# A change to a kernel

A Trainium2 kernel in Tile for eight cores. Each change is traced through the code before it is run; then its result is given, and at the end why.

## The inputs

From the reference program:

~~~python
kernel_name = 'mk_decoder_preln_d1_seqx_r4_4657a9'
~~~

The reference program's inputs, by name, type and shape, before any split over the cores:

~~~text
x: bfloat16 [8, 256, 512]
ctx_2048: bfloat16 [8, 256, 512]
L0_attn_in_proj_w: bfloat16 [10272, 512]
L0_attn_conv_w: bfloat16 [6144, 1, 4]
L0_attn_conv_b: bfloat16 [6144]
L0_attn_dt_bias: bfloat16 [32]
L0_attn_A_log: bfloat16 [32]
L0_attn_D: bfloat16 [32]
L0_attn_norm_w: bfloat16 [4096]
L0_attn_out_proj_w: bfloat16 [512, 4096]
L0_ffn_gate_up_proj: bfloat16 [4, 512, 1024]
L0_ffn_down_proj: bfloat16 [4, 512, 512]
~~~

## The kernel

This version passes the check below.

~~~python
import numpy as np
from contextlib import ExitStack
import concourse.bass as bass
import concourse.tile as tile
from concourse import mybir
from concourse.libnrt import ArmIdentity, logical_to_physical_core_id
from concourse.replica_groups import get_dma_mask_from_physical
ALL = ("core_a", "core_b", "hbm")
F32 = mybir.dt.float32
BF = mybir.dt.bfloat16
ACT = mybir.ActivationFunctionType
OP = mybir.AluOpType
AX = mybir.AxisListType
def input_shard_spec():
    return {"x": (ALL, None, None), "ctx_2048": (ALL, None, None)}
def _consts():
    ident = np.eye(128, dtype=np.float32)
    U = np.triu(np.ones((128, 128), np.float32))
    am = np.zeros((128, 128), np.float32)
    bm = np.zeros((128, 128), np.float32)
    for k in range(32):
        for i in range(4):
            am[96 + k, 4 * k + i] = 2.0 ** (30 * i)
            bm[96 + k, 4 * k + i] = -(2.0 ** (-14 - 30 * i))
        bm[96 + k, : 4 * k] = -(2.0**20)
    P = np.zeros((128, 128), np.float32)
    for tok in range(128):
        P[tok, (tok % 4) * 32 + tok // 4] = 1
    sel = np.zeros((128, 32), np.float32)
    for k in range(96):
        sel[k, k % 32] = 1
    bo = np.kron(np.eye(4), np.ones((32, 32))).astype(np.float32)
    mm = np.zeros((128, 4, 4), np.float32)
    for i in range(80):
        if i % 64 < 16:
            mm[i, (i % 64) // 4, i % 4] = 1
    return np.concatenate([ident, U, np.ones((128, 128), np.float32), bm, P, sel, bo, mm.reshape(128, 16), am], 1)
def kernel(tc, ins, outs):
    nc = tc.nc
    out = outs[0]
    x, ctx = ins["x"], ins["ctx_2048"]
    w_in, conv_w, conv_b = ins["L0_attn_in_proj_w"], ins["L0_attn_conv_w"], ins["L0_attn_conv_b"]
    w_out = ins["L0_attn_out_proj_w"]
    gup, dwn = ins["L0_ffn_gate_up_proj"], ins["L0_ffn_down_proj"]
    cnp = _consts()
    CW = cnp.shape[1]
    cd = nc.inline_tensor(cnp.astype(mybir.dt.np(BF)), name="kconst")
    V, S, G, T = nc.vector, nc.scalar, nc.gpsimd, nc.tensor
    with ExitStack() as st:
        cp = st.enter_context(tc.sbuf_pool(name="const", bufs=1))
        ps = st.enter_context(tc.psum_pool(name="ps", bufs=1))
        def bank(tag, bufs, shape, dt=F32, name=None):
            return ps.tile(shape, dt, name=name or tag, tag=tag, bufs=bufs)
        ET = mybir.EngineType
        st.enter_context(tc.manual_schedule(engines={ET.SP, ET.PE, ET.DVE, ET.Activation, ET.Pool}))
        def load_w(r0, R):
            w = wp.tile([128, 4, R], BF, name="w%d" % R, tag="w%d" % R, bufs=(1 if R == 32 else NW))
            nc.sync.dma_start_transpose(out=w[:], in_=w_in[r0 : r0 + R, :])
            return w
        NW = 8
        x_sb = cp.tile([128, 2, 512], BF, name="x_sb")
        S.dma_start(out=x_sb[:], in_=x[0].rearrange("(t p) e -> p t e", p=128))
        cst = cp.tile([128, CW], BF, name="cst")
        S.dma_start(out=cst[:], in_=cd[:, :])
        prm = cp.tile([48, 768], BF, name="prm")
        G.memset(prm[:, 640:768], 0.0)
        rows = cp.tile([128, 96], BF, name="rows")
        ctx_sb = cp.tile([128, 2, 512], BF, name="ctx_sb")
        cz = cp.tile([128, 8, 512], BF, name="cz")
        G.memset(cz[:], 0.0)
        wk = st.enter_context(tc.sbuf_pool(name="wk", bufs=1))
        wp = st.enter_context(tc.sbuf_pool(name="wst", bufs=1))
        wdt = load_w(10240, 32)
        nc.sync.dma_start(out=prm[:, 0:512], in_=conv_w.rearrange("(j p) o k -> j (p o k)", p=128))
        nc.sync.dma_start(out=prm[:, 512:640], in_=conv_b.rearrange("(j p) -> j p", p=128))
        nc.sync.dma_start(out=prm[0:32, 640:768], in_=ins["L0_attn_norm_w"].rearrange("(j p) -> j p", p=128))
        wbc = [load_w(8192, 512)]
        for i, n in enumerate(["L0_attn_dt_bias", "L0_attn_A_log", "L0_attn_D"]):
            nc.sync.dma_start(out=rows[:, 32 * i : 32 * i + 32], in_=ins[n][:].partition_broadcast(128))
        wbc += [load_w(8192 + 512 * i, 512) for i in range(1, 4)]
        wX, wZ, Wo = [], [], []
        for i in range(8):
            wX.append(load_w(4096 + 512 * i, 512))
            wZ.append(load_w(512 * i, 512))
            if i in (0, 2, 4, 7):
                j = min(i // 2, 3)
                wo = wp.tile([128, 8, 512], BF, name="wo", tag="wo", bufs=3)
                Wo.append(wo)
                nc.sync.dma_start_transpose(out=wo[:], in_=w_out[:, 1024 * j : 1024 * j + 1024])
            if i == 1:
                nc.sync.dma_start(out=ctx_sb[:], in_=ctx[0].rearrange("(t p) e -> p t e", p=128))
                for j in range(4):
                    nc.sync.dma_start(out=cz[32 * j : 32 * j + 32].rearrange("p (t j) e -> p t j e", t=2)[:, :, j, :],
                                      in_=ctx[0].rearrange("(t j p) e -> j p t e", t=2, j=4)[j])
        gu, dn = [], []
        for hf in range(2):
            for e in range(4):
                w = wp.tile([128, 4, 512], BF, name="wgu", tag="w512", bufs=NW)
                nc.sync.dma_start(out=w[:], in_=gup[e].rearrange("(k p) f -> p k f", p=128)[:, :, 512 * hf : 512 * hf + 512])
                gu.append(w)
        for q in range(2):
            w = wp.tile([128, 8, 512], BF, name="wo", tag="wo", bufs=3)
            for e in range(2):
                nc.sync.dma_start(out=w[:, 4 * e : 4 * e + 4, :], in_=dwn[2 * q + e].rearrange("(k p) f -> p k f", p=128))
                dn.append(w[:, 4 * e : 4 * e + 4, :])
        ident = cst[:, 0:128]
        Ub = cst[:, 128:384]
        ones_bf = cst[:, 256:384]
        bmask = cst[:, 384:512]
        perm = cst[:, 512:640]
        sel = cst[:, 640:672]
        bones = cst[:, 672:800]
        mm = cst[:, 800:816].rearrange("p (j m) -> p j m", j=4)
        amask = cst[:, 816:944]
        S.preload_act_table_set("natural_log_exp_and_others")
        mhalf = cp.tile([128, 2], F32, name="mhalf")
        V.memset(mhalf[:], -0.5)
        wmt = cp.tile([128, 512], BF, name="wmt")
        V.memset(wmt[:], 0.001)
        xnT = cp.tile([128, 4, 256], BF, name="xnT")
        prT = cp.tile([128, 6, 48], F32, name="prT")
        ndt = cp.tile([128, 2, 32], F32, name="ndt")
        c96 = cp.tile([128, 384], BF, name="c96")
        selm = cp.tile([128, 32, 128], BF, name="selm")
        ctxT = cp.tile([128, 4, 8, 33], BF, name="ctxT")
        mxr = cp.tile([128, 16], BF, name="mxr")
        neg = cp.tile([16, 128], BF, name="neg")
        kmx = cp.tile([128, 2], F32, name="kmx")
        P = [cp.tile([128, 4, 512], BF, name="P%d" % i) for i in range(2)]
        rf = cp.tile([128, 96], F32, name="rf")
        x1 = [cp.tile([128, 512], F32, name="x1_%d" % t) for t in range(2)]
        x2 = [cp.tile([128, 512], F32, name="x2_%d" % t) for t in range(2)]
        qn = [cp.tile([128, 512], BF, name="qn%d" % t) for t in range(2)]
        flag = cp.tile([1, 2], mybir.dt.int32, name="flag")
        GE = (ET.PE, ET.DVE, ET.Activation)
        SC = float(1.0 / np.sqrt(np.float32(32.0)))
        pa = st.enter_context(tc.sbuf_pool(name="pa", bufs=1))
        BC = pa.tile([128, 16, 256], BF, name="BC")
        CBm = pa.tile([128, 8, 384], BF, name="CBm")
        def stats(src, mv, sp):
            stt = sp.tile([128, 6], F32, name="lnst", tag="lnst", bufs=2)
            V.bn_stats(stt[:], src)
            V.bn_aggr(mv, stt[:])
        def rsq(var, n, mul, eps, sp):
            tmp = sp.tile([128, n], F32, name="rst%d" % n, tag="rst%d" % n, bufs=2)
            rs = sp.tile([128, n], F32, name="rsv%d" % n, tag="rsv%d" % n, bufs=2)
            V.tensor_scalar(tmp[:], var, mul, eps, OP.mult, OP.add)
            G.tensor_tensor(rs[:], tmp[:], mhalf[:, 0:n], OP.pow)
            return rs
        def warm(n):
            d = bank("a", 3, [128, 512], name="warm")
            for _ in range(n):
                T.matmul(d[:], wmt[:, 0:128], wmt[:], start=True, stop=True)
        zps = []
        for i in range(4):
            zp = pa.tile([128, 2, 260], BF, name="zp%d" % i)
            G.memset(zp[:, :, 0:4], 0.0)
            zps.append(zp)
        xn = pa.tile([128, 2, 512], BF, name="xn")
        mv = pa.tile([128, 2, 2], F32, name="l1mv")
        for t in range(2):
            stats(x_sb[:, t, :], mv[:, t, :], pa)
        rs = rsq(mv[:, :, 1], 2, 1.0, 1e-5, pa)
        warm(6)
        Uf = pa.tile([128, 256], F32, name="Uf")
        V.tensor_copy(Uf[:], Ub)
        for t in range(2):
            V.tensor_scalar(xn[:, t, :], x_sb[:, t, :], mv[:, t, 0:1], rs[:, t : t + 1], OP.subtract, OP.mult)
        tpp = bank("b", 3, [128, 6, 48], BF)
        for k in range(4):
            T.transpose(tpp[:, k, :], prm[:, 0:512].rearrange("j (p k) -> j p k", k=4)[:, :, k], ident[0:48, 0:48])
        T.transpose(tpp[:, 4, :], prm[:, 512:640], ident[0:48, 0:48])
        T.transpose(tpp[:, 5, :], prm[:, 640:768], ident[0:48, 0:48])
        warm(5)
        for t in range(2):
            tp = bank("c", 2, [128, 4, 128], BF)
            for k in range(4):
                T.transpose(tp[:, k, :], xn[:, t, 128 * k : 128 * k + 128], ident)
            if t == 0:
                V.tensor_copy(xnT[:, :, 0:128], tp[:])
            else:
                V.tensor_copy(xnT[:, :, 128:256], tp[:])
        V.tensor_copy(prT[:], tpp[:])
        V.tensor_copy(rf[:], rows[:])
        f = lambda n, sh: pa.tile(sh, F32, name=n, bufs=1)
        eA = f("eA", [128, 32])
        S.activation(eA[:], rf[:, 32:64], ACT.Exp)
        def diag(blk, n):
            dg = pa.tile([128, n, 128], BF, name="dg", tag="dg%d" % n, bufs=4)
            G.affine_select(out=dg[:], in_=prT[:, 0:n, blk : blk + 1].to_broadcast([128, n, 128]),
                            compare_op=OP.is_equal, fill=0.0, base=0, pattern=[[0, n], [-1, 128]], channel_multiplier=1)
            return dg
        def mk_DI(g):
            d = pa.tile([128, 4, 128], BF, name="DIg", tag="DIg", bufs=L + 1)
            for i in range(4):
                h = 4 * g + i
                G.affine_select(out=d[:, i, :], in_=rf[:, 64 + h : 65 + h].to_broadcast([128, 128]),
                                compare_op=OP.is_equal, fill=0.0, base=0, pattern=[[-1, 128]], channel_multiplier=1)
            return d
        def mk_sel(q):
            G.tensor_copy(selm[0:96, 8 * q : 8 * q + 8], sel[0:96, 8 * q : 8 * q + 8, None].to_broadcast([96, 8, 128]))
            G.tensor_copy(selm[96:128, 8 * q : 8 * q + 8], amask[96:128, None, :].to_broadcast([32, 8, 128]))
        dps = bank("c", 2, [128, 2, 32])
        for t in range(2):
            for k in range(4):
                T.matmul(dps[:, t, :], xnT[:, k, 128 * t : 128 * t + 128], wdt[:, k, :], start=(k == 0), stop=(k == 3))
        v = f("v", [128, 2, 32])
        V.tensor_tensor(v[:], dps[:], rf[:, None, 0:32].to_broadcast([128, 2, 32]), OP.add)
        av_ = f("av", [128, 2, 32])
        V.scalar_tensor_tensor(av_[:], v[:], -1.0, v[:], OP.mult, OP.max)
        ev = f("ev", [128, 2, 32])
        S.activation(ev[:], av_[:], ACT.Exp, scale=-1.0)
        lg = f("lg1", [128, 2, 32])
        S.activation(lg[:], ev[:], ACT.Ln, bias=1.0)
        dt_f = f("dtf", [128, 2, 32])
        V.scalar_tensor_tensor(dt_f[:], v[:], 0.0, lg[:], OP.max, OP.add)
        dcl = f("dcl", [128, 2, 32])
        V.tensor_scalar(dcl[:], dt_f[:], 1e-37, None, OP.max)
        ldt = f("ldt", [128, 2, 32])
        S.activation(ldt[:], dcl[:], ACT.Ln)
        a3 = f("a3", [128, 2, 3, 32])
        for t in range(2):
            V.scalar_tensor_tensor(a3[:, t], dt_f[:, t : t + 1, :].to_broadcast([128, 3, 32]), -1.0,
                                   eA[:, None, :].to_broadcast([128, 3, 32]), OP.mult, OP.mult)
        def cums():
            cc = bank("c", 2, [128, 2, 32])
            T.matmul(cc[:, 0, :], Uf[:, 0:128], a3[:, 0, 0, :], start=True, stop=True)
            T.matmul(cc[:, 1, :], Uf[:, 0:128], a3[:, 1, 0, :], start=True, stop=False)
            T.matmul(cc[:, 1, :], Uf[:, 128:256], a3[:, 0, 0, :], start=False, stop=True)
            cr = bank("c", 2, [96, 256])
            a3m = a3[:].rearrange("p t r h -> p t (r h)")
            T.matmul(cr[:], a3m[:, 0, :], Uf[:], start=True, stop=False)
            T.matmul(cr[:, 128:256], a3m[:, 1, :], Uf[:, 0:128], start=False, stop=True)
            V.tensor_tensor(ndt[:], ldt[:], cc[:], OP.subtract)
            H = pa.tile([96, 256], BF, name="cH", bufs=1)
            V.tensor_copy(H[:], cr[:])
            R1 = pa.tile([96, 256], F32, name="cR1", bufs=1)
            V.tensor_tensor(R1[:], cr[:], H[:], OP.subtract)
            V.tensor_copy(c96[0:32, 0:256], H[0:32, :])
            M1 = pa.tile([96, 256], BF, name="cM1", bufs=1)
            V.tensor_copy(M1[:], R1[:])
            V.tensor_tensor(R1[:], R1[:], M1[:], OP.subtract)
            V.tensor_copy(c96[32:64, 0:256], M1[32:64, :])
            V.tensor_copy(c96[64:96, 0:256], R1[64:96, :])
            V.tensor_copy(c96[0:96, 256:384], c96[0:96, 128:256])
        L = 3
        zi = [0]
        def proj(w, pr):
            p = bank("a", 3, [128, 2, 256])
            for b in range(2):
                c0 = (2 * pr + b) * 128
                for k in range(4):
                    T.matmul(p[:, b, :], w[:, k, c0 : c0 + 128], xnT[:, k, :], start=(k == 0), stop=(k == 3))
            return p
        def zpad(p):
            zp = zps[zi[0] % 4]
            zi[0] += 1
            S.copy(zp[:, :, 4:260], p[:])
            return zp
        def dconv(zp, blk0):
            acc = pa.tile([128, 2, 256], BF, name="cacc", tag="cacc", bufs=2)
            for b in range(2):
                blk = blk0 + b
                V.tensor_scalar(acc[:, b, :], zp[:, b, 4:260], prT[:, 3, blk : blk + 1], prT[:, 4, blk : blk + 1], OP.mult, OP.add)
            for k in (2, 1, 0):
                for b in range(2):
                    blk = blk0 + b
                    V.scalar_tensor_tensor(acc[:, b, :], zp[:, b, k + 1 : k + 257], prT[:, k, blk : blk + 1], acc[:, b, :], OP.mult, OP.add)
            return acc
        def bc_pe(i, zp, dgs):
            cv = bank("b", 3, [128, 2, 256])
            for b in range(2):
                for k in range(4):
                    T.matmul(cv[:, b, :], dgs[b][:, k, :], zp[:, b, k + 1 : k + 257], start=(k == 0), stop=(k == 3))
            return cv
        def bc_pe_silu(i, cv):
            for b in range(2):
                blk = 2 * i + b
                S.activation(BC[:, blk, :], cv[:, b, :], ACT.Silu, bias=prT[:, 4, 32 + blk : 33 + blk])
        def x_pe(zp, dgs):
            cv = bank("b", 3, [128, 2, 2, 128], name="xcv")
            for b in range(2):
                for t in range(2):
                    for k in range(4):
                        T.matmul(cv[:, t, b, :], zp[:, b, 128 * t + k + 1 : 128 * t + k + 129], dgs[b][:, k, :], start=(k == 0), stop=False)
                    T.matmul(cv[:, t, b, :], ones_bf, dgs[b][:, 4, :], start=False, stop=True)
            return cv
        def x_tr(acc):
            cv = bank("b", 3, [128, 2, 2, 128], BF, name="xtr")
            for b in range(2):
                for t in range(2):
                    T.transpose(cv[:, t, b, :], acc[:, b, 128 * t : 128 * t + 128], ident)
            return cv
        Xs, zs, Ds, Es, ys, hs = {}, {}, {}, {}, {}, {}
        def bc_exp(g, t):
            h0 = 4 * g
            E = Es[g, t] = pa.tile([128, 4, 128 + 128 * t], BF, name="E%d" % t, tag="E%d" % t, bufs=2 + t)
            if t == 0:
                bc = bank("a", 3, [128, 4, 128])
                for i in range(4):
                    T.matmul(bc[:, i, :], selm[:, h0 + i, :], c96[:, 0:128], start=True, stop=True)
                for i in range(4):
                    S.activation(E[:, i, :], bc[:, i, :], ACT.Exp, bias=ndt[:, 0, h0 + i : h0 + i + 1])
                return
            for j in range(2):
                bc = bank("a", 3, [128, 2, 256])
                for i in range(2):
                    T.matmul(bc[:, i, :], selm[:, h0 + 2 * j + i, :], c96[:, 128:384], start=True, stop=True)
                for i in range(2):
                    h = h0 + 2 * j + i
                    for s in range(2):
                        S.activation(E[:, 2 * j + i, 128 * s : 128 * s + 128], bc[:, i, 128 * s : 128 * s + 128], ACT.Exp, bias=ndt[:, s, h : h + 1])
        def emul(g, t):
            E, g0 = Es[g, t], 4 * (g % 2)
            if t == 0:
                V.tensor_tensor(E[:], E[:], CBm[:, g0 : g0 + 4, 0:128], OP.mult)
                V.tensor_tensor(E[:], E[:], Ds[g][:], OP.add)
                return
            for j in range(2):
                V.tensor_tensor(E[:, 2 * j : 2 * j + 2, :], E[:, 2 * j : 2 * j + 2, :], CBm[:, g0 + 2 * j : g0 + 2 * j + 2, 128:384], OP.mult)
            V.tensor_tensor(E[:, :, 128:256], E[:, :, 128:256], Ds[g][:], OP.add)
        def y_mm(g, t):
            E = Es.pop((g, t))
            y = ys[g, t] = bank("b", 3, [128, 4, 128], name="y")
            for i in range(4):
                for s in range(t + 1):
                    T.matmul(y[:, i, :], Xs[g][:, s, i, :], E[:, i, 128 * s : 128 * s + 128], start=(s == 0), stop=(s == t))
        def gate(g, t, eng=None):
            hT = pa.tile([128, 4, 128], BF, name="hT", tag="hT", bufs=4)
            V.tensor_tensor(hT[:], ys.pop((g, t))[:], zs[g][:, :, 128 * t : 128 * t + 128], OP.mult)
            h2 = pa.tile([128, 4, 128], BF, name="h2", tag="h2", bufs=2)
            (eng or G).tensor_tensor(h2[:], hT[:], hT[:], OP.mult)
            hs[g, t] = (hT, h2)
        def outp(g, t, tag="c"):
            op = bank(tag, 2 if tag == "c" else 3, [128, 512], name="op")
            for i in range(4):
                T.matmul(op[:], hs[g, t][0][:, i, :], Wo[g // 2][:, (4 * g + i) % 8, :], start=(i == 0), stop=(i == 3))
            return op
        def sumsq(l):
            ss = bank("b", 3, [128, len(l)], name="ss")
            for n, (g, t) in enumerate(l):
                h2 = hs.pop((g, t))[1]
                for i in range(4):
                    T.matmul(ss[:, n : n + 1], h2[:, i, :], ones_bf[:, 0:1], start=(i == 0), stop=(i == 3))
            return rsq(ss[:], len(l), 1.0 / 512, 1e-6, pa)
        def acc_x1(g, t, op, rs):
            V.scalar_tensor_tensor(x1[t][:], op[:], rs, x_sb[:, t, :] if g == 0 else x1[t][:], OP.mult, OP.add)
        def cb_mm(g):
            cb = bank("c", 2, [128, 384], name="cb")
            T.matmul(cb[:, 0:256], BC[:, g, 0:128], BC[:, 8 + g, :], start=True, stop=True)
            T.matmul(cb[:, 256:384], BC[:, g, 128:256], BC[:, 8 + g, 128:256], start=True, stop=True)
            V.tensor_copy(CBm[:, g, :], cb[:])
        def mk_dgs(i):
            dgs[i] = [diag(32 + 2 * i, 4), diag(33 + 2 * i, 4)]
        DV = (1, 3)
        dgs, zp, cv = {}, {}, {}
        mk_dgs(0)
        mk_dgs(2)
        zp[0] = zpad(proj(wbc[0], 0))
        zp[1] = zpad(proj(wbc[0], 1))
        a1 = dconv(zp[1], 34)
        cums()
        zp[2] = zpad(proj(wbc[1], 0))
        cv[0] = bc_pe(0, zp[0], dgs[0])
        bc_pe_silu(0, cv[0])
        mk_dgs(4)
        zp[3] = zpad(proj(wbc[1], 1))
        S.activation(BC[:, 2:4, :], a1[:], ACT.Silu)
        cv[2] = bc_pe(2, zp[2], dgs[2])
        bc_pe_silu(2, cv[2])
        mk_dgs(5)
        a3_ = dconv(zp[3], 38)
        zp[4] = zpad(proj(wbc[2], 0))
        zp[5] = zpad(proj(wbc[2], 1))
        mk_dgs(6)
        cv[4] = bc_pe(4, zp[4], dgs[4])
        bc_pe_silu(4, cv[4])
        zp[6] = zpad(proj(wbc[3], 0))
        S.activation(BC[:, 6:8, :], a3_[:], ACT.Silu)
        cv[5] = bc_pe(5, zp[5], dgs[5])
        bc_pe_silu(5, cv[5])
        mk_dgs(7)
        zp[7] = zpad(proj(wbc[3], 1))
        cb_mm(0)
        cb_mm(1)
        cv[6] = bc_pe(6, zp[6], dgs[6])
        bc_pe_silu(6, cv[6])
        xd = {0: [diag(0, 5), diag(1, 5)]}
        G.memset(c96[96:128, 128:256], 0.0)
        G.tensor_copy(c96[96:128, 0:128], bmask[96:128, :])
        G.tensor_copy(c96[96:128, 256:384], bmask[96:128, :])
        mk_sel(0)
        z0 = zpad(proj(wX[0], 0))
        cb_mm(2)
        cb_mm(3)
        cv[7] = bc_pe(7, zp[7], dgs[7])
        bc_pe_silu(7, cv[7])
        k2s = {}
        def attn_ctx(t):
            tp = bank("b", 3, [128, 4, 128], BF)
            for k in range(4):
                T.transpose(tp[:, k, :], ctx_sb[:, t, 128 * k : 128 * k + 128], ident)
            V.tensor_copy(ctxT[:, :, 4 * t : 4 * t + 4, 0:32], tp[:].rearrange("p k (h c) -> p k h c", h=4))
            k2s[t] = pa.tile([128, 512], BF, name="k2", tag="k2", bufs=1)
            V.tensor_tensor(k2s[t][:], ctx_sb[:, t, :], ctx_sb[:, t, :], OP.mult)
        def attn_kb(t):
            kb = bank("b", 3, [128, 512], name="kb")
            T.matmul(kb[:], bones, k2s[t][:], start=True, stop=True)
            V.tensor_reduce(kmx[:, t : t + 1], kb[:], AX.X, OP.max)
        Ds[0] = mk_DI(0)
        for g in range(8):
            todo = [(g - lag, t) for t, lag in ((0, 1), (1, L)) if g - lag >= 0]
            Xs[g] = pa.tile([128, 2, 4, 128], BF, name="Xg", tag="Xg", bufs=L + 1)
            zs[g] = pa.tile([128, 4, 256], BF, name="zg", tag="zg", bufs=L + 1)
            if g > 0:
                z0 = zpad(proj(wX[g], 0))
            z1 = zpad(proj(wX[g], 1))
            if g == 0:
                cb_mm(4)
                cb_mm(5)
            acc = dconv(z1, 4 * g + 2)
            bc_exp(g, 0)
            if g + 1 - L >= 0:
                bc_exp(g + 1 - L, 1)
            for w in todo:
                y_mm(*w)
            cv0 = x_pe(z0, xd.pop(g))
            for w in todo:
                gate(*w)
            pz0 = proj(wZ[g], 0)
            S.activation(Xs[g][:, :, 0:2, :], cv0[:], ACT.Silu)
            S.activation(zs[g][:, 0:2, :], pz0[:], ACT.Silu)
            pz1 = proj(wZ[g], 1)
            S.activation(zs[g][:, 2:4, :], pz1[:], ACT.Silu)
            ops = []
            if todo:
                ops.append(outp(*todo[0]))
            cv1 = x_tr(acc)
            S.activation(Xs[g][:, :, 2:4, :], cv1[:], ACT.Silu)
            if len(todo) > 1:
                ops.append(outp(*todo[1]))
            emul(g, 0)
            if g == 0:
                cb_mm(6)
                cb_mm(7)
            if g + 1 - L >= 0:
                emul(g + 1 - L, 1)
            for j in range(4 * g, 4 * g + 4):
                V.tensor_scalar(Wo[j // 8][:, j % 8, :], Wo[j // 8][:, j % 8, :], prT[:, 5, j : j + 1], None, OP.mult)
            if todo:
                rs = sumsq(todo)
                if g == 7:
                    y_mm(7, 0)
                    gate(7, 0, V)
                for n, (gg, t) in enumerate(todo):
                    acc_x1(gg, t, ops[n], rs[:, n : n + 1])
            if g < 7:
                xd[g + 1] = [diag(4 * g + 4, 5), diag(4 * g + 5, 5)]
                Ds[g + 1] = mk_DI(g + 1)
            if g in (0, 2, 4):
                mk_sel(g // 2 + 1)
            if g == 1:
                V.memset(neg[:], -1.0)
                V.memset(ctxT[:, :, :, 32:33], 1.0)
            if g in (3, 5):
                attn_ctx((g - 3) // 2)
            if g in (4, 6):
                attn_kb((g - 4) // 2)
        TMAX = float(32.0 * 75.0 * 75.0)
        oks, ons, fst = {}, {}, {}
        def ln_a(src, key):
            m = wk.tile([128, 2], F32, name="lnmv", tag="lnmv", bufs=2)
            stats(src, m[:], wk)
            fst[key] = (m, rsq(m[:, 1:2], 1, 1.0, 1e-5, wk))
        def ln_b(src, dst, key):
            m, r = fst.pop(key)
            V.tensor_scalar(dst, src, m[:, 0:1], r[:], OP.subtract, OP.mult)
        def q_apply(t):
            ln_b(x1[t][:], qn[t][:], ("q", t))
            q2 = wk.tile([128, 512], BF, name="q2", tag="q2", bufs=1)
            V.tensor_tensor(q2[:], qn[t][:], qn[t][:], OP.mult)
            return q2
        def q_bound(t, q2):
            qb = bank("c", 2, [128, 512], name="qb")
            T.matmul(qb[:], bones, q2[:], start=True, stop=True)
            qmx = wk.tile([128, 1], F32, name="qmx", tag="qmx", bufs=2)
            V.tensor_reduce(qmx[:], qb[:], AX.X, OP.max)
            oks[t] = wk.tile([128, 1], BF, name="ok", tag="ok", bufs=2)
            V.tensor_scalar(oks[t][:], qmx[:], kmx[:, t : t + 1], TMAX, OP.mult, OP.is_le)
        def q_flag(t):
            fl = bank("c", 2, [1, 1], name="fl")
            T.matmul(fl[:], oks[t][:], ones_bf[:, 0:1], start=True, stop=True)
            V.tensor_copy(flag[:, t : t + 1], fl[:])
        def guard(t):
            v = nc.values_load(flag[0:1, t : t + 1], engines=GE, min_val=0, max_val=128)
            with tc.If(v < 128, preferred_fallthrough_block=False):
                mz = row_max(t)
                Pf = BC[:, 0:8].rearrange("p (n a) b -> p n (a b)", n=4)
                for j in range(4):
                    logits(t, j, Pf, mz)
                    av(t, j, Pf)
        def logits(t, j, Pj=None, mz=None):
            Pj = P[j % 2] if Pj is None else Pj
            for n in range(4):
                lt = bank("a", 3, [128, 512], name="lt")
                T.matmul(lt[:], cz[:, 4 * t + j, 128 * n : 128 * n + 128], qn[t][:], start=True, stop=mz is None)
                if mz is not None:
                    T.matmul(lt[:], neg[:], mz[:, j].rearrange("p a b -> p (a b)"), start=False, stop=True)
                S.activation(Pj[:, n, :], lt[:], ACT.Exp, scale=SC)
        def av(t, j, Pj=None):
            hh, Pj = 4 * t + j, P[j % 2] if Pj is None else Pj
            if t not in ons:
                ons[t] = wk.tile([128, 4, 4, 32], BF, name="on", tag="on", bufs=2)
            ov = bank("b", 3, [128, 4, 33], name="ov")
            for m in range(4):
                for n in range(4):
                    T.matmul(ov[:, m, :], Pj[:, n, 128 * m : 128 * m + 128], ctxT[:, n, hh, :], start=(n == 0), stop=(n == 3))
            rd = wk.tile([128, 4], F32, name="rd", tag="rd", bufs=2)
            V.reciprocal(rd[:], ov[:, :, 32])
            V.tensor_tensor(ons[t][:, :, j, :], ov[:, :, 0:32], rd[:, :, None].to_broadcast([128, 4, 32]), OP.mult)
        def fin(t):
            at = bank("b", 3, [128, 4, 128], name="at")
            for m in range(4):
                T.matmul(at[:, m, :], ons[t][:, m].rearrange("p j c -> p (j c)"), ident, start=True, stop=True)
            V.tensor_tensor(x2[t][:], at[:].rearrange("p a b -> p (a b)"), x1[t][:], OP.add)
        def row_max(t):
            for j in range(4):
                for m in range(4):
                    lg = bank("a", 3, [128, 512], name="lgf")
                    T.matmul(lg[:], qn[t][:, 128 * m : 128 * m + 128], cz[:, 4 * t + j, :], start=True, stop=True)
                    V.tensor_reduce(mxr[:, 4 * j + m : 4 * j + m + 1], lg[:], AX.X, OP.max)
            mT = bank("b", 3, [16, 128], BF, name="mT")
            T.transpose(mT[:], mxr[:], ident)
            mz = BC[0:16, 8:16].rearrange("p (j a) (b c) -> p j (a b) c", j=4, c=128)
            for j in range(4):
                V.tensor_tensor(mz[:, j], mT[:, None, :].to_broadcast([16, 4, 128]),
                                mm[0:16, j, :, None].to_broadcast([16, 4, 128]), OP.mult)
            return mz
        F = {}
        def f_x2b(t):
            F["x2b", t] = wk.tile([128, 512], BF, name="x2b", tag="x2b", bufs=2)
            G.tensor_copy(F["x2b", t][:], x2[t][:])
        def f_tr(t):
            tp = bank("b", 3, [128, 4, 128], BF, name="tpx")
            for k in range(4):
                T.transpose(tp[:, k, :], F["xf", t][:, 128 * k : 128 * k + 128], perm)
            F["xfT", t] = wk.tile([128, 4, 128], BF, name="xfT", tag="xfT", bufs=2)
            V.tensor_copy(F["xfT", t][:], tp[:])
        def f_xf(t):
            F["xf", t] = wk.tile([128, 512], BF, name="xf", tag="xf", bufs=2)
            ln_b(x2[t][:], F["xf", t][:], ("f", t))
        def f_gu(t, hf):
            pg = F["pg", t, hf] = bank("c", 2, [128, 2, 256], name="pg")
            for u in range(2):
                for k in range(4):
                    for e in range(4):
                        T.matmul(pg[32 * e : 32 * e + 32, u, :], F["xfT", t][:, k, 32 * e : 32 * e + 32],
                                 gu[4 * u + e][:, k, 256 * hf : 256 * hf + 256],
                                 start=(k == 0), stop=(k == 3), tile_position=(0, 32 * e))
            th = F["th", t, hf] = wk.tile([128, 256], F32, name="th", tag="th", bufs=2)
            S.activation(th[:], pg[:, 0, :], ACT.Tanh, scale=0.5)
        def f_act(t, hf):
            th, pg = F["th", t, hf], F["pg", t, hf]
            V.scalar_tensor_tensor(th[:], th[:], 1.0, pg[:, 0, :], OP.add, OP.mult)
            it = F["it", t, hf] = wk.tile([128, 256], BF, name="it", tag="it", bufs=2)
            V.scalar_tensor_tensor(it[:], th[:], 0.5, pg[:, 1, :], OP.mult, OP.mult)
        def f_tr2(t, hf):
            tp = bank("b", 3, [128, 2, 128], BF, name="tpi")
            for k in range(2):
                T.transpose(tp[:, k, :], F["it", t, hf][:, 128 * k : 128 * k + 128], ident)
            F["iT", t, hf] = wk.tile([128, 2, 128], BF, name="iT", tag="iT", bufs=2)
            V.tensor_copy(F["iT", t, hf][:], tp[:])
        def f_dn(t, hf):
            if hf == 0:
                F["o", t] = bank("b", 3, [128, 512], name="o")
                T.matmul(F["o", t][:], perm, F["x2b", t][:], start=True, stop=False, skip_group_check=True)
            o = F["o", t]
            for k in range(2):
                for e in range(4):
                    T.matmul(o[32 * e : 32 * e + 32, :], F["iT", t, hf][:, k, 32 * e : 32 * e + 32], dn[e][:, 2 * hf + k, :],
                             start=False, stop=(hf == 1 and k == 1), skip_group_check=True, tile_position=(0, 32 * e))
            if hf == 1 and t == 0:
                S.copy(mine[0][:], o[:])
            elif hf == 1:
                V.tensor_copy(mine[1][:, 0:256], o[:, 0:256])
                S.copy(mine[1][:, 256:512], o[:, 256:512])
        mine = [wk.tile([128, 512], BF, name="mine%d" % t) for t in range(2)]
        eb = [None, wk.tile([128, 8, 512], BF, name="eb1")]
        def gather(t):
            for arm in tc.SwitchCoreId(engines=[ET.Pool, ET.SP, ET.Activation], n=128):
                rank = arm.logical % 8
                base = arm.logical - rank
                dst = logical_to_physical_core_id(base, arm.node_id_4)
                to = ArmIdentity(dst, n=128).pa
                c.remote_dma(eb[t][:, rank, :], mine[t][:], remote_sem=c.sems[t], pid=to.pnc, routing_id=to.rid,
                             dma_engine_mask=get_dma_mask_from_physical(arm.pa.phys, to.phys))
                if rank == 0:
                    total = sum(bin(get_dma_mask_from_physical(logical_to_physical_core_id(base + r, arm.node_id_4), dst)).count("1")
                                for r in range(8))
                    c.wait_inc(c.sems[t], total, acquire=[eb[t][:]])
                    for e in range(4):
                        eng = nc.sync if t == 0 or e % 2 == 0 else nc.scalar
                        eng.dma_start(out=out.rearrange("r (t g e) h -> t e g r h", t=2, e=4)[t, e],
                                      in_=eb[t][32 * e : 32 * e + 32, :, :])
        def op1(g, t):
            op = outp(g, t)
            rs = sumsq([(g, t)])
            acc_x1(g, t, op, rs[:])
        bc_exp(6, 1)
        y_mm(5, 1)
        op70 = outp(7, 0, "a")
        rs70 = sumsq([(7, 0)])
        gate(5, 1, V)
        acc_x1(7, 0, op70, rs70[:])
        ln_a(x1[0][:], ("q", 0))
        emul(6, 1)
        op51 = outp(5, 1)
        rs51 = sumsq([(5, 1)])
        bc_exp(7, 1)
        q2 = q_apply(0)
        acc_x1(5, 1, op51, rs51[:])
        y_mm(6, 1)
        logits(0, 0)
        gate(6, 1, V)
        emul(7, 1)
        op61 = outp(6, 1)
        rs61 = sumsq([(6, 1)])
        logits(0, 1)
        y_mm(7, 1)
        gate(7, 1, V)
        acc_x1(6, 1, op61, rs61[:])
        op71 = outp(7, 1)
        rs71 = sumsq([(7, 1)])
        av(0, 0)
        logits(0, 2)
        acc_x1(7, 1, op71, rs71[:])
        ln_a(x1[1][:], ("q", 1))
        q_bound(0, q2)
        av(0, 1)
        logits(0, 3)
        q2 = q_apply(1)
        q_flag(0)
        av(0, 2)
        logits(1, 0)
        q_bound(1, q2)
        av(0, 3)
        logits(1, 1)
        guard(0)
        fin(0)
        ln_a(x2[0][:], ("f", 0))
        f_x2b(0)
        q_flag(1)
        av(1, 0)
        f_xf(0)
        logits(1, 2)
        f_tr(0)
        av(1, 1)
        f_gu(0, 0)
        logits(1, 3)
        f_act(0, 0)
        f_gu(0, 1)
        av(1, 2)
        f_act(0, 1)
        guard(1)
        f_tr2(0, 0)
        f_tr2(0, 1)
        f_dn(0, 0)
        av(1, 3)
        eb[0] = wp.tile([128, 8, 512], BF, name="wo", tag="wo", bufs=3)
        c = st.enter_context(tc.collective(replica_groups=[list(range(8))], shared_outs=[eb[0][:], eb[1][:]], sems=2))
        fin(1)
        ln_a(x2[1][:], ("f", 1))
        f_dn(0, 1)
        f_x2b(1)
        f_xf(1)
        warm(4)
        f_tr(1)
        warm(2)
        gather(0)
        f_gu(1, 0)
        f_gu(1, 1)
        f_act(1, 0)
        f_tr2(1, 0)
        f_act(1, 1)
        f_dn(1, 0)
        warm(2)
        f_tr2(1, 1)
        f_dn(1, 1)
        gather(1)
~~~

## The check

Each version is built for the chip and then run in the instruction-level simulator with its race detector on. The run must end, and the outputs must be finite and agree with the reference within bounds. A version can fail by a data race, a semaphore race, a deadlock, NaN or inf, wrong values, a read of memory that it has not written, or a refusal by the build. The simulator fills memory that was never written with NaN and refuses most reads of bytes that still belong to an earlier tile. Tile gives a tile its slot at its first write; tiles of one tag take their slots in the order in which the code first writes them, while other ready work may be reordered; a deadlock over slots is found when the kernel is built.

## Change 1, to the kernel above

~~~diff
--- before.py
+++ after.py
@@ -115,6 +115,7 @@
         S.preload_act_table_set("natural_log_exp_and_others")
         mhalf = cp.tile([128, 2], F32, name="mhalf")
         V.memset(mhalf[:], -0.5)
+        idf = cp.tile([128, 2, 128], F32, name="idf")
         wmt = cp.tile([128, 512], BF, name="wmt")
         V.memset(wmt[:], 0.001)
         xnT = cp.tile([128, 4, 256], BF, name="xnT")
@@ -129,7 +130,6 @@
         P = [cp.tile([128, 4, 512], BF, name="P%d" % i) for i in range(2)]
         rf = cp.tile([128, 96], F32, name="rf")
         x1 = [cp.tile([128, 512], F32, name="x1_%d" % t) for t in range(2)]
-        x2 = [cp.tile([128, 512], F32, name="x2_%d" % t) for t in range(2)]
         qn = [cp.tile([128, 512], BF, name="qn%d" % t) for t in range(2)]
         flag = cp.tile([1, 2], mybir.dt.int32, name="flag")
         GE = (ET.PE, ET.DVE, ET.Activation)
@@ -310,14 +310,14 @@
                     h = h0 + 2 * j + i
                     for s in range(2):
                         S.activation(E[:, 2 * j + i, 128 * s : 128 * s + 128], bc[:, i, 128 * s : 128 * s + 128], ACT.Exp, bias=ndt[:, s, h : h + 1])
-        def emul(g, t):
+        def emul(g, t, eng=None):
             E, g0 = Es[g, t], 4 * (g % 2)
             if t == 0:
                 V.tensor_tensor(E[:], E[:], CBm[:, g0 : g0 + 4, 0:128], OP.mult)
                 V.tensor_tensor(E[:], E[:], Ds[g][:], OP.add)
                 return
             for j in range(2):
-                V.tensor_tensor(E[:, 2 * j : 2 * j + 2, :], E[:, 2 * j : 2 * j + 2, :], CBm[:, g0 + 2 * j : g0 + 2 * j + 2, 128:384], OP.mult)
+                (eng if j and eng else V).tensor_tensor(E[:, 2 * j : 2 * j + 2, :], E[:, 2 * j : 2 * j + 2, :], CBm[:, g0 + 2 * j : g0 + 2 * j + 2, 128:384], OP.mult)
             V.tensor_tensor(E[:, :, 128:256], E[:, :, 128:256], Ds[g][:], OP.add)
         def y_mm(g, t):
             E = Es.pop((g, t))
@@ -451,7 +451,11 @@
                 rs = sumsq(todo)
                 if g == 7:
                     y_mm(7, 0)
+                    bc_exp(6, 1)
                     gate(7, 0, V)
+                    y_mm(5, 1)
+                    op70 = outp(7, 0, "a")
+                    gate(5, 1, V)
                 for n, (gg, t) in enumerate(todo):
                     acc_x1(gg, t, ops[n], rs[:, n : n + 1])
             if g < 7:
@@ -461,6 +465,8 @@
                 mk_sel(g // 2 + 1)
             if g == 1:
                 V.memset(neg[:], -1.0)
+                G.tensor_copy(idf[:, 0], ident)
+                G.tensor_copy(idf[:, 1], perm)
                 V.memset(ctxT[:, :, :, 32:33], 1.0)
             if g in (3, 5):
                 attn_ctx((g - 3) // 2)
@@ -497,11 +503,11 @@
                 mz = row_max(t)
                 Pf = BC[:, 0:8].rearrange("p (n a) b -> p n (a b)", n=4)
                 for j in range(4):
-                    logits(t, j, Pf, mz)
+                    logits(t, j, None, Pf, mz)
                     av(t, j, Pf)
-        def logits(t, j, Pj=None, mz=None):
+        def logits(t, j, ns=None, Pj=None, mz=None):
             Pj = P[j % 2] if Pj is None else Pj
-            for n in range(4):
+            for n in range(4) if ns is None else ns:
                 lt = bank("a", 3, [128, 512], name="lt")
                 T.matmul(lt[:], cz[:, 4 * t + j, 128 * n : 128 * n + 128], qn[t][:], start=True, stop=mz is None)
                 if mz is not None:
@@ -518,11 +524,14 @@
             rd = wk.tile([128, 4], F32, name="rd", tag="rd", bufs=2)
             V.reciprocal(rd[:], ov[:, :, 32])
             V.tensor_tensor(ons[t][:, :, j, :], ov[:, :, 0:32], rd[:, :, None].to_broadcast([128, 4, 32]), OP.mult)
-        def fin(t):
-            at = bank("b", 3, [128, 4, 128], name="at")
+        def fin_a(t):
+            F["at", t] = bank("b", 3, [128, 4, 128], name="at")
+            T.matmul(F["at", t][:].rearrange("p a b -> p (a b)"), idf[:, 0], x1[t][:], start=True, stop=False, skip_group_check=True)
+        def fin_b(t):
+            at = F["at", t]
             for m in range(4):
-                T.matmul(at[:, m, :], ons[t][:, m].rearrange("p j c -> p (j c)"), ident, start=True, stop=True)
-            V.tensor_tensor(x2[t][:], at[:].rearrange("p a b -> p (a b)"), x1[t][:], OP.add)
+                T.matmul(at[:, m, :], ons[t][:, m].rearrange("p j c -> p (j c)"), ident, start=False, stop=True, skip_group_check=True)
+            F["x2", t] = at[:].rearrange("p a b -> p (a b)")
         def row_max(t):
             for j in range(4):
                 for m in range(4):
@@ -537,18 +546,27 @@
                                 mm[0:16, j, :, None].to_broadcast([16, 4, 128]), OP.mult)
             return mz
         F = {}
+        def f_ln(t):
+            m = wk.tile([128, 2], F32, name="lnmv", tag="lnmv", bufs=2)
+            stats(F["x2", t], m[:], wk)
+            F["xf", t] = wk.tile([128, 512], BF, name="xf", tag="xf", bufs=2)
+            V.tensor_scalar(F["xf", t][:], F["x2", t], m[:, 0:1], None, OP.subtract)
+            F["rs", t] = rsq(m[:, 1:2], 1, 1.0, 1e-5, wk)
         def f_x2b(t):
             F["x2b", t] = wk.tile([128, 512], BF, name="x2b", tag="x2b", bufs=2)
-            G.tensor_copy(F["x2b", t][:], x2[t][:])
+            S.copy(F["x2b", t][:], F["x2", t])
         def f_tr(t):
             tp = bank("b", 3, [128, 4, 128], BF, name="tpx")
             for k in range(4):
                 T.transpose(tp[:, k, :], F["xf", t][:, 128 * k : 128 * k + 128], perm)
             F["xfT", t] = wk.tile([128, 4, 128], BF, name="xfT", tag="xfT", bufs=2)
             V.tensor_copy(F["xfT", t][:], tp[:])
-        def f_xf(t):
-            F["xf", t] = wk.tile([128, 512], BF, name="xf", tag="xf", bufs=2)
-            ln_b(x2[t][:], F["xf", t][:], ("f", t))
+        def f_rs(t):
+            rp = bank("b", 3, [128, 1], name="rp")
+            T.matmul(rp[:], idf[:, 1], F["rs", t][:], start=True, stop=True)
+            rr = F["rr", t] = wk.tile([128, 2], F32, name="rr", tag="rr", bufs=2)
+            V.tensor_scalar(rr[:, 0:1], rp[:], 0.5, None, OP.mult)
+            V.scalar_tensor_tensor(rr[:, 1:2], rr[:, 0:1], 2.0, rr[:, 0:1], OP.mult, OP.mult)
         def f_gu(t, hf):
             pg = F["pg", t, hf] = bank("c", 2, [128, 2, 256], name="pg")
             for u in range(2):
@@ -558,18 +576,18 @@
                                  gu[4 * u + e][:, k, 256 * hf : 256 * hf + 256],
                                  start=(k == 0), stop=(k == 3), tile_position=(0, 32 * e))
             th = F["th", t, hf] = wk.tile([128, 256], F32, name="th", tag="th", bufs=2)
-            S.activation(th[:], pg[:, 0, :], ACT.Tanh, scale=0.5)
+            S.activation(th[:], pg[:, 0, :], ACT.Tanh, scale=F["rr", t][:, 0:1])
         def f_act(t, hf):
             th, pg = F["th", t, hf], F["pg", t, hf]
             V.scalar_tensor_tensor(th[:], th[:], 1.0, pg[:, 0, :], OP.add, OP.mult)
             it = F["it", t, hf] = wk.tile([128, 256], BF, name="it", tag="it", bufs=2)
-            V.scalar_tensor_tensor(it[:], th[:], 0.5, pg[:, 1, :], OP.mult, OP.mult)
+            V.scalar_tensor_tensor(it[:], th[:], F["rr", t][:, 1:2], pg[:, 1, :], OP.mult, OP.mult)
         def f_tr2(t, hf):
             tp = bank("b", 3, [128, 2, 128], BF, name="tpi")
             for k in range(2):
                 T.transpose(tp[:, k, :], F["it", t, hf][:, 128 * k : 128 * k + 128], ident)
             F["iT", t, hf] = wk.tile([128, 2, 128], BF, name="iT", tag="iT", bufs=2)
-            V.tensor_copy(F["iT", t, hf][:], tp[:])
+            (S.copy if t == 1 else V.tensor_copy)(F["iT", t, hf][:], tp[:])
         def f_dn(t, hf):
             if hf == 0:
                 F["o", t] = bank("b", 3, [128, 512], name="o")
@@ -585,55 +603,56 @@
                 V.tensor_copy(mine[1][:, 0:256], o[:, 0:256])
                 S.copy(mine[1][:, 256:512], o[:, 256:512])
         mine = [wk.tile([128, 512], BF, name="mine%d" % t) for t in range(2)]
-        eb = [None, wk.tile([128, 8, 512], BF, name="eb1")]
+        GR = [[(0, 1, 2, 4, 3, 5, 6, 7)], [(0, 1), (2, 4), (5, 6), (3, 7)]]
+        eb = [[None], [wk.tile([128, len(l), 512], BF, name="eb1%d" % i) for i, l in enumerate(GR[1])]]
         def gather(t):
+            s0 = len(GR[0]) * t
             for arm in tc.SwitchCoreId(engines=[ET.Pool, ET.SP, ET.Activation], n=128):
                 rank = arm.logical % 8
                 base = arm.logical - rank
                 dst = logical_to_physical_core_id(base, arm.node_id_4)
                 to = ArmIdentity(dst, n=128).pa
-                c.remote_dma(eb[t][:, rank, :], mine[t][:], remote_sem=c.sems[t], pid=to.pnc, routing_id=to.rid,
-                             dma_engine_mask=get_dma_mask_from_physical(arm.pa.phys, to.phys))
+                mask = lambda r: get_dma_mask_from_physical(logical_to_physical_core_id(base + r, arm.node_id_4), dst)
+                i = [rank in l for l in GR[t]].index(True)
+                c.remote_dma(eb[t][i][:, GR[t][i].index(rank), :], mine[t][:], remote_sem=c.sems[s0 + i], pid=to.pnc, routing_id=to.rid,
+                             dma_engine_mask=mask(rank))
                 if rank == 0:
-                    total = sum(bin(get_dma_mask_from_physical(logical_to_physical_core_id(base + r, arm.node_id_4), dst)).count("1")
-                                for r in range(8))
-                    c.wait_inc(c.sems[t], total, acquire=[eb[t][:]])
-                    for e in range(4):
-                        eng = nc.sync if t == 0 or e % 2 == 0 else nc.scalar
-                        eng.dma_start(out=out.rearrange("r (t g e) h -> t e g r h", t=2, e=4)[t, e],
-                                      in_=eb[t][32 * e : 32 * e + 32, :, :])
+                    for i, l in enumerate(GR[t]):
+                        c.wait_inc(c.sems[s0 + i], sum(bin(mask(r)).count("1") for r in l), acquire=[eb[t][i][:]])
+                        for n, r in enumerate(l):
+                            eng = nc.sync if t == 0 or n % 2 == 0 else nc.scalar
+                            eng.dma_start(out=out[r, 128 * t : 128 * t + 128].rearrange("(g e) h -> e g h", e=4), in_=eb[t][i][:, n, :])
         def op1(g, t):
             op = outp(g, t)
             rs = sumsq([(g, t)])
             acc_x1(g, t, op, rs[:])
-        bc_exp(6, 1)
-        y_mm(5, 1)
-        op70 = outp(7, 0, "a")
         rs70 = sumsq([(7, 0)])
-        gate(5, 1, V)
+        op51 = outp(5, 1)
         acc_x1(7, 0, op70, rs70[:])
         ln_a(x1[0][:], ("q", 0))
-        emul(6, 1)
-        op51 = outp(5, 1)
+        emul(6, 1, G)
         rs51 = sumsq([(5, 1)])
         bc_exp(7, 1)
+        y_mm(6, 1)
         q2 = q_apply(0)
+        gate(6, 1, V)
         acc_x1(5, 1, op51, rs51[:])
-        y_mm(6, 1)
-        logits(0, 0)
-        gate(6, 1, V)
-        emul(7, 1)
+        emul(7, 1, G)
+        logits(0, 0, (0, 1, 2))
         op61 = outp(6, 1)
         rs61 = sumsq([(6, 1)])
-        logits(0, 1)
+        logits(0, 0, (3,))
+        logits(0, 1, (0, 1))
         y_mm(7, 1)
         gate(7, 1, V)
         acc_x1(6, 1, op61, rs61[:])
+        logits(0, 1, (2, 3))
+        av(0, 0)
+        logits(0, 2, (0,))
         op71 = outp(7, 1)
         rs71 = sumsq([(7, 1)])
-        av(0, 0)
-        logits(0, 2)
         acc_x1(7, 1, op71, rs71[:])
+        logits(0, 2, (1, 2, 3))
         ln_a(x1[1][:], ("q", 1))
         q_bound(0, q2)
         av(0, 1)
@@ -643,47 +662,46 @@
         av(0, 2)
         logits(1, 0)
         q_bound(1, q2)
+        fin_a(0)
         av(0, 3)
         logits(1, 1)
+        q_flag(1)
         guard(0)
-        fin(0)
-        ln_a(x2[0][:], ("f", 0))
+        fin_b(0)
+        av(1, 0)
+        f_ln(0)
         f_x2b(0)
-        q_flag(1)
-        av(1, 0)
-        f_xf(0)
         logits(1, 2)
+        av(1, 1)
+        logits(1, 3)
         f_tr(0)
-        av(1, 1)
+        f_rs(0)
         f_gu(0, 0)
-        logits(1, 3)
+        av(1, 2)
         f_act(0, 0)
         f_gu(0, 1)
-        av(1, 2)
+        guard(1)
+        fin_a(1)
+        av(1, 3)
         f_act(0, 1)
-        guard(1)
+        fin_b(1)
+        f_ln(1)
+        f_x2b(1)
         f_tr2(0, 0)
+        f_dn(0, 0)
+        f_tr(1)
         f_tr2(0, 1)
-        f_dn(0, 0)
-        av(1, 3)
-        eb[0] = wp.tile([128, 8, 512], BF, name="wo", tag="wo", bufs=3)
-        c = st.enter_context(tc.collective(replica_groups=[list(range(8))], shared_outs=[eb[0][:], eb[1][:]], sems=2))
-        fin(1)
-        ln_a(x2[1][:], ("f", 1))
+        eb[0] = [wp.tile([128, 8, 512], BF, name="wo", tag="wo", bufs=3)]
+        c = st.enter_context(tc.collective(replica_groups=[list(range(8))], shared_outs=[e[:] for l in eb for e in l], sems=5))
+        f_rs(1)
+        f_gu(1, 0)
         f_dn(0, 1)
-        f_x2b(1)
-        f_xf(1)
-        warm(4)
-        f_tr(1)
-        warm(2)
+        f_gu(1, 1)
         gather(0)
-        f_gu(1, 0)
-        f_gu(1, 1)
         f_act(1, 0)
         f_tr2(1, 0)
         f_act(1, 1)
         f_dn(1, 0)
-        warm(2)
         f_tr2(1, 1)
         f_dn(1, 1)
         gather(1)
~~~

### Trace

1. Hunks in order.
 - `idf` [128,2,128] F32 is added to `cp`; both `x2` tiles go.
 - `emul` gains `eng`, used for its j=1 multiply.
 - At g=7, `bc_exp(6,1)`, `y_mm(5,1)`, `op70` (tag "a") and `gate(5,1,V)` move inside the loop.
 - At g=1, Pool fills `idf`.
 - `logits` gains `ns`.
 - `fin` becomes `fin_a`/`fin_b`, and x2 stays in a "b" bank.
 - `f_ln` and `f_rs` replace `ln_a`/`f_xf`. `f_x2b` moves to ScalarE. tanh and `it` scale by `rr`.
 - `f_tr2` copies on ScalarE for t=1.
 - `GR` splits `eb[1]` into four tiles; semaphores go from 2 to 5; the output DMAs are per rank.
 - The tail is reordered and `warm` calls are dropped.

2. `idf`. Pool writes `idf[:, 0]` from `ident` and `idf[:, 1]` from `perm` at g=1, after the `cst` DMA. The first read is in `fin_a(0)`, after the loop. Space: +1 KiB for `idf`, −4 KiB for `x2`; the four `eb1` tiles of 2 KiB equal the old 8 KiB. SBUF shrinks.

3. `emul(6,1,G)`. Its operands `E` and `CBm` are SBUF BF tiles, legal for Pool. VectorE takes heads 0-1 and Pool heads 2-3. The following V add reads all four heads' 128:256 range, a tracked dependency on Pool's write. `y_mm` follows in the text. Closed.

4. g=7. `todo` is (6,0),(4,1). Does `y_mm(5,1)` see a masked E? `emul(g + 1 - L, 1)` is `emul(5,1)`, issued earlier in that trip. E1 has 3 slots: (4,1) was read by `y_mm(4,1)`, leaving (5,1) and (6,1). `bc_exp(7,1)` comes after `y_mm(5,1)`.
 - `hT`, 4 slots: (6,0),(4,1),(7,0),(5,1). `gate(6,1)` reuses one whose `outp` is already issued.
 - `h2`, 2 slots: (6,0),(4,1) are read by `sumsq(todo)`; (7,0),(5,1) take them. `rs70` frees one before `gate(6,1)`, `rs51` the other before `gate(7,1)`.
 - Tag "c": `ops[0]`, `ops[1]` stay live until `acc_x1`; `op70` uses "a", and `op51` comes after both are read.
 - Tag "a": the two `bc` tiles are read before more are needed; `op70` is live alone until `acc_x1(7,0)`.
 The x1[1] sums run 4,5,6,7 in order.

5. `logits`. The guard passes `None, Pf, mz`, matching the new signature. P[0]: head 0 is written as (0,1,2) then (3,), then `av(0,0)`, then head 2's n=0 and n=1..3. P[1]: (0,1) then (2,3), and `av(0,1)` before `logits(0,3)`. Tile t=1: `av(1,0)` precedes `logits(1,2)`, and `av(1,1)` precedes `logits(1,3)`. Every n is written exactly once before its read. `q_apply(0)` precedes the first logits, and `q_bound(1)` precedes `q_flag(1)`.

6. `fin_a`. Both operands are F32, N=512, one 2 KiB bank; the Trainium skill's TensorE page allows a 128×512 moving operand for all dtypes. start=True clears the bank's bits and writes x1 everywhere. `fin_b`'s four matmuls have start=False and land where bits are set, so each adds. The skill's PSUM page states exactly this rule. Nothing else starts a group in that bank, since the tile is live. Group checks are skipped on both, as `f_dn` does with `perm` and its tiles.

7. Does holding `at` in "b" (3 banks) starve others? `at0` is live from `fin_a(0)` to `f_x2b(0)`. `ov` of `av(0,3)`, then `mT` and four `ov` in the guard, then `ov` of `av(1,0)` pass through. At most one is live beside it; inside the guard `mT` is read before the first `ov`. A strictly rotating slot order would reach `at0`'s bank and stall, but slots come from a free pool at first write, so two banks keep circulating. `at1`: only `av(1,3)` and guard-free code beside it.

8. Later "b" use: `o(0)` is live from `f_dn(0,0)`, while `f_tr(1)`, `f_tr2(0,1)` and `f_rs(1)` each take one and release it. Then `f_dn(0,1)` ends `o(0)`. `o(1)` is live beside `tpi`. Two live at once, again within 3. Tag "c": `pg(0,0)` is read by `f_act(0,0)` before `f_gu(0,1)`; `pg(1,0)` and `pg(1,1)` fill both with no third. `th`, `it`, `iT`, `xfT`, `x2b` have 2 slots each and never three live.

9. x2 readers in PSUM: bn_stats and tensor_scalar on VectorE, copy on ScalarE. Both may read PSUM, and no Pool operand is PSUM: `rsq` hands Pool `tmp` in SBUF. Could V and S collide on the bank? Same-bank accesses by two engines within a tensor are serialised by the scheduler's dependency tracker.

10. Arithmetic. `xf` = x2 − mean, so pg lacks r. `perm` sends token tok to row (tok%4)*32+tok//4, for both `xfT` columns and `rp`, so rows agree. rr0 = 0.5r gives tanh(0.5·r·pg0). rr1 = (0.5r·2)·0.5r = 0.5r². The result is (1+tanh)·pg0·0.5r²·pg1 = silu(r·pg0)·(r·pg1). Correct. `F["rs",0]` is read by `f_rs(0)` before `f_ln(1)`. `rr` is written before each `f_gu`, which reads it.

11. Gather. s0 = 0 for t=0 and 1 for t=1; indices 0 and 1..4 are five semaphores. t=0: rank 4 goes to slot 3 and rank 3 to slot 4, and the output loop maps n=3 to r=4. t=1: rank 3 is group 3 slot 0, rank 7 slot 1. `GR[1]` covers all eight ranks. Each wait's total sums the masks of its own group, the same function as the senders' masks; no other DMA raises that semaphore. `acquire` covers the tile then read.

12. Output DMA: destination `(g e) h -> e g h` is [4,32,512], source is [128,512]. Row p=32e+g maps to token 4g+e in both walks, 65,536 elements each. Are unequal shapes refused? The skill's DMA page describes copies whose two sides' dims are split differently, and picks k from both outer dims (here k=4). The builder's own check is not printed.

13. `eb[0]` takes the "wo" slot of `Wo[3]`, last read by `op71`, long before; dn tiles hold the other two. After `gather(0)` no Pool compute is needed, so its wait blocks nothing another core needs.

14. Weighing: no ordering, slot or value fault was found. The riskiest new access is `at` accumulated across the guard, closed by start=True in `fin_a` and start=False in `fin_b` on a live bank. The remaining doubt is the unequal DMA shapes, which would be a build refusal. The forecast is a pass.

Verdict before the run: it passes the check (chance of passing: 77 in 100).

### Result

The version deadlocked.

~~~text
concourse.bass_interp.DeadlockException: Deadlock detected!
Tile mT_2222 (needed by I-2173, BassTileConditionalBlock from kernel.py::502) is waiting for a slot of tag 'b' of pool 'ps' (bufs=3); only 1 of that tag's slots is held (by at_2124), but this control-flow block can't start until as many are free as its body uses.
If the tiles on a line above must be live at the same time, raise bufs= for their tag or give some of them another tag.
Core 0, ins I-2372, InstMatmult from kernel.py::533 deadlocked waiting for instruction I-2371, InstTensorTensor from kernel.py::526 to complete in instruction I-2372
Core 0, ins I-2372, InstMatmult from kernel.py::533 deadlocked waiting for instruction I-2335, InstTensorTensor from kernel.py::526 to complete in instruction I-2372
Core 0, ins I-2372, InstMatmult from kernel.py::533 deadlocked waiting for instruction I-2173, BassTileConditionalBlock from kernel.py::502 to start in instruction I-2372
Core 0, ins I-2373, InstMatmult from kernel.py::533
~~~

## Trying a fix

The message says that `mT_2222`, in the conditional block I-2173, waits for tag 'b' (3 slots) while `at_2124` holds one. As the message puts it for tag 'b', this block can't start until as many of the tag's slots are free as its body uses. The guard's body takes one `mT` and four `ov` from "b", so likely all three. The change set this off by putting `fin_a(0)` before `guard(0)`: `at` stays live until `f_x2b(0)`. I-2372, a matmul of `fin_b`, waits for the block, so `at` is never released. Step 7 counted live tiles, not the block's start condition. The message is cut after I-2373. The repair needs a bank that the body does not use. Tag "c" is one, and it keeps `fin_a(0)` early, which moving that call would not. `fin_a(1)` already follows `guard(1)`.

~~~diff
--- before.py
+++ after.py
@@ -526,5 +526,5 @@
             V.tensor_tensor(ons[t][:, :, j, :], ov[:, :, 0:32], rd[:, :, None].to_broadcast([128, 4, 32]), OP.mult)
         def fin_a(t):
-            F["at", t] = bank("b", 3, [128, 4, 128], name="at")
+            F["at", t] = bank("c", 2, [128, 4, 128], name="at")
             T.matmul(F["at", t][:].rearrange("p a b -> p (a b)"), idf[:, 0], x1[t][:], start=True, stop=False, skip_group_check=True)
         def fin_b(t):
~~~

With `at` in "c", no "b" slot is held at either guard. Tag "c" then runs `at0`, `fl(1)`, `pg(0,0)`, `pg(0,1)`, `at1`, `pg(1,0)`, `pg(1,1)`. At most two are live: `f_x2b(0)` precedes `f_gu(0,0)`, `f_act(0,0)` precedes `fin_a(1)`, and `f_x2b(1)` precedes `f_gu(1,1)`. PSUM keeps eight banks. The deadlock may still hide a fault in the regrouped gather or in the accumulation across the block; a pass is likelier. Chance of passing: 80 in 100.

The patched version passed the check.

The run confirms that `at` in tag "b" was the fault; the patched version passed in the simulator, without a run on a chip. The patch cures the fault for the check: the guard's body takes nothing from "c", so `fin_a(0)` stays early. It gives up room in "c": `at` now shares two slots with `fl` and `pg`, so `fin_a(1)` waits for a slot that `pg` tiles use too. No other place needs mending.

## Why change 1 failed

The rule comes from the message: a control-flow block starts only once as many slots of each tag are free as its body uses for tiles first written in it. Tiles inside the body may reuse slots, but that does not let the block start on fewer. `fin_b(0)` cannot run ahead of the block either, since it reads `ons[0]`, which the arm's `av` may rewrite. In the original kernel `fin(0)` stood wholly after `guard(0)`, so no `b` tile was live across the block.

On a chip. The build stops while the instructions are being ordered, so no program exists and nothing reaches a chip.

The trace in hindsight. The forecast of a pass was wrong, at step 7. It asked the right question, whether holding `at` starves tag `b`, and closed it with "slots come from a free pool at first write, so two banks keep circulating". That treats the tiles of the arm as straight-line code, which takes slots one by one. Listing the tiles live across `guard(0)`, with their tags, would have shown the conflict; the patched version still holds `at` there, but in a tag that the body does not use.

Step 14 then named the right access, "`at` accumulated across the guard", but closed it only for values by the start flags, not for slots. Step 13 speaks of what the gather's wait blocks; by default `c.wait_inc` executes nothing and holds no engine.

To carry over. When a change leaves a tile's first write ahead of a control-flow block, such as a `tc.If`, and its last read behind it, count the slots of that tag that the body uses for tiles first written in it against those left free before the block starts. Reuse between tiles inside the body does not settle that count.
